# A change to a kernel

A Trainium2 kernel in Tile. Each change is traced through the code before it is run; then its result is given, and at the end why.

## The inputs

From the reference program:

~~~python
kernel_name = 'mk_seq_preln_d2_jaxref_r4_53f6dd'
~~~

The reference program's inputs, by name, type and shape:

~~~text
L0_attn_x: float32 [4, 1024, 256]
L0_attn_ln_w: float32 [256]
L0_attn_ln_b: float32 [256]
L0_attn_Wi: float32 [64, 256]
L0_attn_bi: float32 [64]
L0_attn_Wf: float32 [64, 256]
L0_attn_bf: float32 [64]
L0_attn_Wz: float32 [64, 256]
L0_attn_bz: float32 [64]
L0_attn_Wo: float32 [64, 256]
L0_attn_bo: float32 [64]
L0_attn_Wp: float32 [256, 64]
L0_attn_bp: float32 [256]
L0_ffn_w12: float32 [8, 1024, 256]
L0_ffn_w3: float32 [8, 256, 512]
L0_ffn_gate_w: float32 [8, 256]
L1_attn_Q: float32 [64, 256, 16]
L1_attn_K: float32 [64, 256, 16]
L1_attn_V: float32 [64, 256, 16]
L1_attn_W: float32 [256, 64, 16]
L1_ffn_gate_w: bfloat16 [32, 256]
L1_ffn_bias: float32 [32]
L1_ffn_W1: bfloat16 [32, 256, 128]
L1_ffn_W3: bfloat16 [32, 256, 128]
L1_ffn_W2: bfloat16 [32, 128, 256]
L1_ffn_sw1: bfloat16 [128, 256]
L1_ffn_sw3: bfloat16 [128, 256]
L1_ffn_sw2: bfloat16 [256, 128]
~~~

## The kernel

This version passes the check below. Parts that the changes do not touch are left out, as marked.

~~~python
from contextlib import ExitStack
import concourse.bass as bass
import concourse.tile as tile
from concourse import mybir
from concourse._compat import with_exitstack
from concourse.masks import make_identity
F32 = mybir.dt.float32
BF16 = mybir.dt.bfloat16
I32 = mybir.dt.int32
AF = mybir.ActivationFunctionType
ALU = mybir.AluOpType
AX = mybir.AxisListType
PSUM = bass.MemoryType.PSUM
DRAM = bass.MemoryType.DRAM
P = 128
B, S, D = 4, 1024, 256
NC_ = D // P
NT = S // P
TT = B * NT
EPS = 1e-5
# ... lines 21 to 23 left out
NQ_A = -(-(B * S - E0 * (P - 1)) // P)
NQ_1 = (B * S + E0 * (P - 1)) // P
NQT = (B * S * K0 + E0 * (P - 1)) // P
NH, DH = 16, 64
E1, I1, K1 = 32, 128, 4
CAP = 2 * (2 * 512) * K1 // E1
# ... lines 30 to 32 left out
LOWEST = -3.0e38
# ... lines 34 to 60 left out
):
    nc = tc.nc
    const = ctx.enter_context(tc.tile_pool(name="const", bufs=1))
# ... lines 64 to 68 left out
    xtp = ctx.enter_context(tc.tile_pool(name="xT", bufs=2))
# ... lines 70 to 72 left out
        for hf in range(2):
# ... lines 74 to 76 left out
    ident = const.tile([P, P], F32, name="ident")
    make_identity(nc, ident)
    eps_t = const.tile([P, 1], F32, name="eps_t")
    nc.gpsimd.memset(eps_t, EPS)
    lower = const.tile([P, P], F32, name="lower0")
# ... lines 82 to 86 left out
    ones = const.tile([P, P], F32, name="ones0")
# ... lines 88 to 90 left out
        nc.scalar.activation(r, var, AF.Sqrt, bias=eps_t)
# ... lines 92 to 94 left out
        mv = pool.tile([P, NT, 2], F32, name=f"mv_{name}", tag="ln_mv")
        for i in range(NT):
            st = pool.tile([P, 6], F32, name=f"st_{name}_{i}", tag="ln_st")
# ... lines 98 to 100 left out
    def normalized_T(pool, ps_pool, ps_tag, b, mv, r, name, evacuate, keep=None, bufs=None):
# ... lines 102 to 108 left out
                xn = pool.tile([P, D], F32, name=f"xn_{name}_{i}", tag="ln_xn", bufs=bufs)
# ... lines 110 to 120 left out
    xTs = {}
    def l3_prepare(b, sm, ps, tag, bufs):
        nm = f"l3_{b}"
        mv, r = ln_stats(sm, b, nm)
        xT = xtp.tile([P, NC_, S], F32, name=f"l3_xT{b}", tag="xT")
        normalized_T(
            sm, ps, tag, b, mv, r, nm,
            lambda c, t0, pt: nc.vector.tensor_copy(xT[:, c, t0 : t0 + 512], pt), bufs=bufs,
        )
        return xT
# ... lines 131 to 136 left out
    with ExitStack() as ph:
        wff = ph.enter_context(tc.tile_pool(name="w_ffn", bufs=1))
        rt = ph.enter_context(tc.tile_pool(name="l2_route", bufs=1))
        mid = ph.enter_context(tc.tile_pool(name="l2_mid", bufs=2))
        sm = ph.enter_context(tc.tile_pool(name="l2_small", bufs=2))
        ps_t = ph.enter_context(tc.tile_pool(name="l2_pst", bufs=2, space=PSUM))
        ps_h = ph.enter_context(tc.tile_pool(name="l2_psh", bufs=1, space=PSUM))
        ps_y = ph.enter_context(tc.tile_pool(name="l2_psy", bufs=1, space=PSUM))
# ... lines 145 to 147 left out
        NU = NT
        HT0 = NT // 2
        HS = S // 2
# ... lines 151 to 185 left out
        slots = rt.tile([P, TT, E0], F32, name="slots0")
# ... lines 187 to 204 left out
                st = sm.tile([P, 6], F32, name=f"st_{name}_{b}_{i}", tag="st", bufs=4)
# ... lines 206 to 219 left out
                    xn = sm.tile([P, D + 2], F32, name=f"xn_{name}_{b}_{i}", tag="xn", bufs=4)[:, :D]
# ... lines 221 to 236 left out
        def l1_unit(u):
# ... lines 238 to 249 left out
            xT = xtp.tile([P, 2, NC_, HS], F32, name=f"l1_xT{u}", tag="xT")
# ... lines 251 to 304 left out
            for q in range(0, HT0, 2):
# ... lines 306 to 308 left out
                for k in range(2):
                    for par in range(2):
                        rows = slice(par * N0, (par + 1) * N0)
# ... lines 312 to 319 left out
        def l2_route(u):
            tiles = tiles_of(u)
            nm = f"l2_{u}"
            var = stats(u, nm)
            rstd0(var, var, nm)
            xT = xtp.tile([P, 2, NC_, HS], F32, name=f"l2_xT{u}", tag="xT")
# ... lines 326 to 348 left out
            run = sm.tile([P, NU + 1, E0], F32, name=f"run_{u}", tag="run")
# ... lines 350 to 356 left out
            pp = ps_t.tile([P, NU, E0], F32, name=f"pos_{u}", tag="t")
# ... lines 358 to 390 left out
        def l2_count(pn, op, name):
            n = 2 * NU + 1 if op == ALU.is_le else 4 * NU
            first = 1 if op == ALU.is_le else 0
            more = sm.tile([P, D + 2], F32, name=f"more_{name}", tag="xn", bufs=4)
            more = more[:, : E0 * (n - first)].rearrange("p (e n) -> p e n", e=E0)
# ... lines 396 to 414 left out
        def l2_tiles(cum, shifts, base, skip, n, name):
# ... lines 416 to 428 left out
            step = rt.tile([P, 2, ns * E0], F32, name=f"step_{name}")
# ... lines 430 to 483 left out
        def l2_load(t, src, n):
# ... lines 485 to 492 left out
            for before in sent[n - LAG : n]:
                wait_for(i, before.name, "rows of the queue")
            return xg
        def l2_rows_T(t, xg, bank):
# ... lines 497 to 499 left out
            pt = bank[:, 0].rearrange("p (c m) -> p c m", c=NC_)
# ... lines 501 to 506 left out
        def l2_hidden(t, xgT, src):
# ... lines 508 to 520 left out
            hid = mid.tile([P, H0], F32, name=f"hid0_{t}", tag="hid")
# ... lines 522 to 524 left out
        def l2_hidden_T(t, hid):
            pt = ps_h.tile([P, H0 // P, P], F32, name=f"phT_{t}", tag="ht")
# ... lines 527 to 531 left out
        def l2_out(t, hidT, e, py):
# ... lines 533 to 537 left out
            ys = mid.tile([P, D], F32, name=f"ys0_{t}", tag="ys", bufs=4)
# ... lines 539 to 543 left out
        def l2_experts(tiles, behind):
# ... lines 545 to 550 left out
            for t in range(n + 2):
# ... lines 552 to 557 left out
                if t == T_LATE:
                    mixer.close()
                    late.append(ph.enter_context(tc.tile_pool(name="l2_psl", bufs=2, space=PSUM)))
                bank = ps_y.tile([P, 2, D], F32, name=f"pxy_{t}", tag="y")
                if t >= 2:
                    py = bank[:, 1]
                    if t >= T_LATE:
                        py = late[0].tile([P, D], F32, name=f"py_{t}", tag="py")
# ... lines 566 to 569 left out
        def l2_take(u, n, back_i, col, rows, behind_inst, pool, tag):
            b, i = tiles_of(u)[n]
            ygs = []
            for k in range(K0):
# ... lines 574 to 580 left out
                if k == 0:
                    wait_for(gather, behind_inst.name, "two gathers a step")
                ygs.append(yg)
            def add():
# ... lines 585 to 629 left out
        half = (NQT - NQ_A) // 2
        listed.append(l2_tiles(cumB, [shB1, shB2], NQ_A, 0, half, "B"))
# ... lines 632 to 644 left out
        tiles = [
# ... lines 646 to 649 left out
        with tc.manual_schedule(engines={mybir.EngineType.PE}):
            l2_experts(tiles, behind)
        later = [
# ... lines 653 to 655 left out
    l4 = ctx.enter_context(tc.tile_pool(name="l4", bufs=1, side="right"))
    l4s = ctx.enter_context(tc.tile_pool(name="l4_small", bufs=1, side="right"))
# ... lines 658 to 661 left out
    sw1_t = l4.tile([P, NC_, I1], F32, name="sw1_t")
    nc.gpsimd.dma_start(out=sw1_t, in_=s_w1)
    sw3_t = l4.tile([P, NC_, I1], F32, name="sw3_t")
    nc.gpsimd.dma_start(out=sw3_t, in_=s_w3)
    sw2_t = l4.tile([P, D], F32, name="sw2_t")
# ... lines 667 to 669 left out
    def l4_iota(name, n, step, base, channel):
        ti = l4s.tile([P, n], I32, name=f"{name}_i", tag=f"iota{n}")
        nc.gpsimd.iota(ti, pattern=[[step, n]], base=base, channel_multiplier=channel)
# ... lines 673 to 679 left out
    for b in range(B):
        nc.vector.tensor_copy(x[b][:, :, XP - 1], tok4[:, b * NT : (b + 1) * NT])
    zeros1 = l4s.tile([P, 512], F32, name="zeros1", tag="shid", bufs=2)[:, :XP]
# ... lines 683 to 690 left out
    class Scatters:
        LAG = 8
        def __init__(self, out, bound):
            self.out, self.bound, self.sent = out, bound, []
        def __call__(self, idx, src):
            i = nc.gpsimd.indirect_dma_start(
                out=self.out, out_offset=bass.IndirectOffsetOnAxis(ap=idx, axis=0),
                in_=src, in_offset=None, bounds_check=self.bound, oob_is_err=False,
            ).ins
            for before in self.sent[-self.LAG + 1 :]:
                tc.declare_no_dep(i, before, reason="different rows")
            if len(self.sent) >= self.LAG:
                wait_for(i, self.sent[-self.LAG].name, "lag")
            self.sent.append(i)
        def wait(self, i):
            for before in self.sent[-self.LAG :]:
                wait_for(i, before.name, "rows")
    to_slots = Scatters(xs_d, NSLOT - 1)
# ... lines 709 to 714 stand in the diff
        half = slice(h * HT, (h + 1) * HT)
        for i in range(h * HT, (h + 1) * HT):
# ... lines 717 to 749 stand in the diff
            selx[:, :, :E1], score, bias1_t.unsqueeze(1).to_broadcast([P, HT, E1])
        )
        top = l4s.tile([P, HT, 8], F32, name=f"top_{nm}", tag="top1")
# ... lines 753 to 758 stand in the diff
        mask = l4s.tile([P, HT, E1], F32, name=f"mask_{nm}", tag="mask1")
        nc.vector.tensor_scalar(mask, rep[:, :, :E1], LOWEST, None, ALU.is_equal)
        run = l4s.tile([P, HT + 1, E1], F32, name=f"run_{nm}", tag="run1", bufs=2)
        if runs1:
            nc.vector.tensor_copy(run[:, 0, :], runs1[-1][:, HT, :])
        else:
            nc.vector.memset(run[:, 0, :], 0.0)
# ... lines 766 to 774 stand in the diff
        nc.vector.scalar_tensor_tensor(free, pp, float(CAP), mask, ALU.is_lt, ALU.mult)
        nc.vector.tensor_mul(slot, slot, free)
        srt = l4s.tile([P, HT, 8], F32, name=f"srt_{nm}", tag="srt1")
        for q in range(HT):
            nc.vector.max(srt[:, q, :], slot[:, q, :])
        srt = srt[:, :, :K1]
        nc.vector.tensor_copy(x[b][:, half, D + 2 : D + 2 + K1], srt)
        none = l4s.tile([P, HT, K1], F32, name=f"none_{nm}", tag="none1")
        nc.vector.tensor_scalar(none, srt, 0.0, float(NSLOT + 1), ALU.is_equal, ALU.mult)
        nc.vector.tensor_add(none, none, srt)
        row = l4s.tile([P, HT, K1], I32, name=f"row_{nm}", tag="row1")
        nc.vector.tensor_scalar(row, none, 1.0, None, ALU.subtract)
# ... lines 787 to 792 stand in the diff
        nc.vector.tensor_scalar_max(gsum, gsum, 1e-12)
        nc.vector.reciprocal(gsum, gsum)
        nc.vector.tensor_mul(score, score, gsum.unsqueeze(2).to_broadcast([P, HT, E1]))
        for k in range(K1):
            eq = l4s.tile([P, HT, E1], F32, name=f"eq_{nm}_{k}", tag="eq1")
            nc.vector.tensor_tensor(
                eq, slot, srt[:, :, k : k + 1].to_broadcast([P, HT, E1]), ALU.is_equal
            )
            nc.vector.tensor_mul(eq, eq, score)
# ... lines 802 to 834 stand in the diff
        nc.vector.tensor_copy(ident_b, ident)
        mask = wat.tile([P, HT * P], F32, name="mask_a")
        nc.gpsimd.memset(mask, 0.0)
        nc.gpsimd.affine_select(
            out=mask[:, 3 * P :], in_=mask[:, 3 * P :], compare_op=ALU.is_ge, fill=-MASKED, base=0,
            pattern=[[-1, P]], channel_multiplier=1,
        )
        NW = NT * 6
        sel_i = sm.tile([NW, NT, 2, 3], I32, name="sel_i", tag="sel_i", bufs=1)
        nc.gpsimd.iota(sel_i, pattern=[[6, NT], [1, 2], [2, 3]], base=0, channel_multiplier=-1)
        sel_z = sm.tile([NW, NT, 2, 3], F32, name="sel_z", tag="sel_z", bufs=1)
        nc.vector.tensor_scalar(sel_z, sel_i, 0.0, None, ALU.is_equal)
        sel_r = sm.tile([NW, NT, 2], F32, name="sel_r", tag="sel_r", bufs=1)
        nc.vector.tensor_reduce(sel_r, sel_z, AX.X, ALU.add)
        sel = wat.tile([NW, NT, 2, DH], BF16, name="sel")
        nc.vector.tensor_copy(sel, sel_r.unsqueeze(3).to_broadcast([NW, NT, 2, DH]))
        wq_t = wat.tile([P, NC_, NH * DH], F32, name="wq_t")
        wk_t = wat.tile([P, NC_, NH * DH], F32, name="wk_t")
        wv_t = wat.tile([P, NC_, NH * DH], F32, name="wv_t")
        for cols in (slice(0, P), slice(P, NH * DH)):
            for w, src in ((wq_t, w_q), (wk_t, w_k), (wv_t, w_v)):
# ... lines 856 to 1047 stand in the diff
        mid = ph.enter_context(tc.tile_pool(name="l4_mid", bufs=2))
        ps_t = ph.enter_context(tc.tile_pool(name="l4_pst", bufs=2, space=PSUM))
        ps_h = ph.enter_context(tc.tile_pool(name="l4_psh", bufs=2, space=PSUM))
        ps_y = ph.enter_context(tc.tile_pool(name="l4_psy", bufs=2, space=PSUM))
        def l4_weights(g):
            es = slice(8 * g, 8 * g + 8)
            tiles = []
            for nm, src, shape in (
                ("w1", e_w1, [P, 8, NC_, I1]), ("w3", e_w3, [P, 8, NC_, I1]), ("w2", e_w2, [P, 8, D])
            ):
                w = wmo.tile(shape, F32, name=f"{nm}_g{g}", tag=f"{nm}_g")
                nc.gpsimd.dma_start(out=w, in_=src[:, es])
                tiles.append(w)
            return tiles
        ew = {g: l4_weights(g) for g in range(3)}
        xs_view = xs_d.rearrange("(e c p) w -> e p c w", c=CAP // P, p=P)
        def l4_load(e):
            xg = mid.tile([P, 2, XP], F32, name=f"xg_{e}", tag="xg", bufs=4)
            to_slots.wait(nc.sync.dma_start(out=xg, in_=xs_view[e]).ins)
            return xg
        def l4_rows_T(e, xg):
            for s in range(2):
                nc.vector.tensor_scalar(
                    xg[:, s, :D], xg[:, s, :D], xg[:, s, D : D + 1], xg[:, s, D + 1 : D + 2],
                    ALU.subtract, ALU.mult,
                )
            eq = mid.tile([P, 2, K1], F32, name=f"heq_{e}", tag="heq")
# ... lines 1075 to 1079 left out
            to = mid.tile([P, 2], F32, name=f"to_{e}", tag="to")
            nc.vector.tensor_reduce(to, eq, AX.X, ALU.add)
            to_i = mid.tile([P, 2], I32, name=f"to_i_{e}", tag="to_i", bufs=4)
            nc.vector.scalar_tensor_tensor(to_i, to, float(FAR), xg[:, :, XP - 1], ALU.add, ALU.add)
            pt = ps_t.tile([P, NC_, CAP], F32, name=f"ptg_{e}", tag="t")
            for c in range(NC_):
                for s in range(2):
                    nc.tensor.transpose(
                        pt[:, c, s * P : (s + 1) * P], xg[:, s, c * P : (c + 1) * P], ident
                    )
            xgT = mid.tile([P, NC_, CAP], F32, name=f"xgT_{e}", tag="xgT")
            nc.scalar.copy(xgT, pt)
            return xgT, to_i
        def l4_hidden(e, xgT):
            w1g, w3g, _ = ew[e // 8]
            p1 = ps_h.tile([P, CAP], F32, name=f"e1_{e}", tag="h1")
            p3 = ps_h.tile([P, CAP], F32, name=f"e3_{e}", tag="h3")
            for w, pq in ((w1g, p1), (w3g, p3)):
# ... lines 1098 to 1101 left out
            hid = mid.tile([P, CAP], F32, name=f"eh_{e}", tag="ehid")
            nc.scalar.activation(hid, p1, AF.Silu)
            nc.vector.tensor_mul(hid, hid, p3)
            return hid
        def l4_out(e, hid, to_i):
            py = ps_y.tile([P, 2, D], F32, name=f"ey_{e}", tag="y")
            for s in range(2):
                nc.tensor.matmul(
                    py[:, s, :], hid[:, s * P : (s + 1) * P], ew[e // 8][2][:, e % 8, :],
                    start=True, stop=True,
                )
            ys = mid.tile([P, 2, D], F32, name=f"ys_{e}", tag="ys", bufs=4)
            nc.scalar.copy(ys, py)
            for s in range(2):
                to_tokens(to_i[:, s : s + 1], ys[:, s, :])
        AHEAD = 3
        xgs = {e: l4_load(e) for e in range(AHEAD)}
        rows = {0: l4_rows_T(0, xgs.pop(0))}
        hids = {}
        for e in range(E1 + 1):
            if e + AHEAD < E1:
                xgs[e + AHEAD] = l4_load(e + AHEAD)
            if e < E1:
                xgT, to_i = rows.pop(e)
                hids[e] = l4_hidden(e, xgT), to_i
            if e + 1 < E1:
                rows[e + 1] = l4_rows_T(e + 1, xgs.pop(e + 1))
            if e >= 1:
                l4_out(e - 1, *hids.pop(e - 1))
# ... lines 1131 to 1137 stand in the diff
            to_tokens.wait(
                nc.sync.dma_start(out=yg, in_=yt_rows[t]).ins
            )
            for k in range(K1):
                nc.vector.scalar_tensor_tensor(
                    x[b][:, i, :D], yg[:, k, :], gates1[:, t, k : k + 1], x[b][:, i, :D],
                    ALU.mult, ALU.add,
                )
            nc.scalar.dma_start(out=out_view[b][:, i, :], in_=x[b][:, i, :D])
def _layout(inputs):
    import numpy as np
# ... lines 1149 to 1152 left out
    arrays = {
# ... lines 1154 to 1162 left out
        "w_q": chunks(g["L1_attn_Q"].transpose(1, 2, 0).reshape(D, NH * DH)),
        "w_k": chunks(g["L1_attn_K"].transpose(1, 2, 0).reshape(D, NH * DH)),
        "w_v": chunks(g["L1_attn_V"].transpose(1, 2, 0).reshape(D, NH * DH)),
# ... lines 1166 to 1190 left out
~~~

## The check

Each version is built for the chip and then run in the instruction-level simulator with its race detector on. The run must end, and the outputs must be finite and agree with the reference within bounds. A version can fail by a data race, a semaphore race, a deadlock, NaN or inf, wrong values, a read of memory that it has not written, or a refusal by the build. The simulator fills memory that was never written with NaN and refuses most reads of bytes that still belong to an earlier tile. Tile gives a tile its slot at its first write; tiles of one tag take their slots in the order in which the code first writes them, while other ready work may be reordered; a deadlock over slots is found when the kernel is built.

## Change 1, to the kernel above

~~~diff
--- before.py
+++ after.py
@@ -709,6 +709,19 @@
     to_tokens = Scatters(yt_d, B * S * K1 - 1)
     runs1 = []
     hid1 = {}
+    def rstd_pieces(var, name):
+        v = l4s.tile([P, NT], F32, name=f"v_{name}", tag="rs_v")[:, : var.shape[-1]]
+        nc.vector.tensor_scalar(v, var, EPS, None, ALU.add)
+        nc.vector.tensor_scalar(var, v, -0.5, None, ALU.pow)
+        t = l4s.tile([P, NT], F32, name=f"t_{name}", tag="rs_t")[:, : var.shape[-1]]
+        nc.vector.tensor_mul(t, var, var)
+        nc.vector.tensor_mul(t, t, v)
+        nc.vector.tensor_scalar(t, t, -0.5, 1.5, ALU.mult, ALU.add)
+        nc.vector.tensor_mul(var, var, t)
+    def mm2(out, lhsT, rhs, start, stop):
+        for par in range(2):
+            r = slice(par * DH, (par + 1) * DH)
+            nc.tensor.matmul(out[r], lhsT[:, r], rhs, start=start, stop=stop)
     def l4_route(b, h, sm, ps, tag):
         nm = f"l4_{b}_{h}"
         HT = NT // 2
@@ -717,33 +730,40 @@
             st = l4s.tile([P, 6], F32, name=f"st_{nm}_{i}", tag="st1")
             nc.vector.bn_stats(st, x[b][:, i, :D])
             nc.vector.bn_aggr(x[b][:, i, D : D + 2], st)
-        r = l4s.tile([P, HT], F32, name=f"r_{nm}", tag="r1")
-        nc.scalar.activation(r, x[b][:, half, D + 1], AF.Sqrt, bias=eps_t)
-        nc.vector.reciprocal(x[b][:, half, D + 1], r)
-        pts = [ps.tile([P, 512], F32, name=f"pt_{nm}_{c}", tag=tag) for c in range(NC_)]
+            if i % 2:
+                yield "dve"
+        rstd_pieces(x[b][:, half, D + 1], nm)
+        xns = []
         for i in range(h * HT, (h + 1) * HT):
             xn = sm.tile([P, D], F32, name=f"xn_{nm}_{i}", tag="ln_xn", bufs=4)
             nc.vector.tensor_scalar(
                 xn, x[b][:, i, :D], x[b][:, i, D : D + 1], x[b][:, i, D + 1 : D + 2],
                 ALU.subtract, ALU.mult,
             )
-            for c in range(NC_):
-                q = i % HT
-                nc.tensor.transpose(
-                    pts[c][:, q * P : (q + 1) * P], xn[:, c * P : (c + 1) * P], ident
-                )
+            xns.append(xn)
         xT = l4s.tile([P, NC_, 512], F32, name=f"xT_{nm}", tag="xT1")
         for c in range(NC_):
-            nc.scalar.copy(xT[:, c, :], pts[c])
+            yield "pe"
+            pt = ps.tile([P, 512], F32, name=f"pt_{nm}_{c}", tag=tag)
+            for q in range(HT):
+                nc.tensor.transpose(
+                    pt[:, q * P : (q + 1) * P], xns[q][:, c * P : (c + 1) * P], ident
+                )
+            yield "post"
+            nc.scalar.copy(xT[:, c, :], pt)
+        yield "pe"
         pl = ps.tile([P, HT, E1], F32, name=f"pl_{nm}", tag=tag)
         for q in range(HT):
             for c in range(NC_):
-                nc.tensor.matmul(
+                mm2(
                     pl[:, q, :], xT[:, c, q * P : (q + 1) * P], gate1_t[:, c, :],
-                    start=(c == 0), stop=(c == NC_ - 1),
-                )
+                    c == 0, c == NC_ - 1,
+                )
+        yield "post"
         score = l4s.tile([P, HT, E1], F32, name=f"score_{nm}", tag="score")
-        nc.scalar.activation(score, pl, AF.Sigmoid)
+        nc.scalar.activation(score, pl, AF.Exp, scale=-1.0)
+        nc.vector.tensor_scalar(score, score, 1.0, None, ALU.add)
+        nc.vector.reciprocal(score, score)
         selx = l4s.tile([P, HT, E1 + 8], F32, name=f"selx_{nm}", tag="selx")
         nc.vector.memset(selx[:, :, E1:], LOWEST)
         nc.vector.tensor_add(
@@ -753,6 +773,7 @@
         for q in range(HT):
             nc.vector.max(top[:, q, :], selx[:, q, :E1])
         nc.vector.memset(top[:, :, K1:], LOWEST)
+        yield "dve"
         rep = l4s.tile([P, HT, E1 + 8], F32, name=f"rep_{nm}", tag="rep1")
         for q in range(HT):
             nc.vector.match_replace(rep[:, q, :], top[:, q, :], selx[:, q, :], LOWEST)
@@ -766,9 +787,13 @@
         runs1.append(run)
         for q in range(HT):
             nc.vector.tensor_add(run[:, q + 1, :], run[:, q, :], mask[:, q, :])
+        yield "pe"
         pp = ps.tile([P, HT, E1], F32, name=f"pos_{nm}", tag=tag)
-        nc.tensor.matmul(pp, lower, mask, start=True, stop=False)
-        nc.tensor.matmul(pp, ones, run[:, :HT, :], start=False, stop=True)
+        for par in range(2):
+            r = slice(par * DH, (par + 1) * DH)
+            nc.tensor.matmul(pp[r], lower[:, r], mask, start=True, stop=False)
+            nc.tensor.matmul(pp[r], ones[:, r], run[:, :HT, :], start=False, stop=True)
+        yield "post"
         slot = l4s.tile([P, HT, E1], F32, name=f"slot_{nm}", tag="slot1")
         nc.vector.tensor_add(slot, pp, slot1.unsqueeze(1).to_broadcast([P, HT, E1]))
         free = l4s.tile([P, HT, E1], F32, name=f"free_{nm}", tag="free1")
@@ -787,6 +812,20 @@
         for q in range(HT):
             for k in range(K1):
                 to_slots(row[:, q, k : k + 1], x[b][:, h * HT + q, :XP])
+        hid = l4s.tile([P, 512], F32, name=f"sh_{nm}", tag="shid", bufs=2)
+        for w in (sw1_t, sw3_t):
+            yield "pe"
+            pt = ps.tile([P, 512], F32, name=f"s{0 if w is sw1_t else 1}_{nm}", tag=tag)
+            for c in range(NC_):
+                mm2(pt, w[:, c, :], xT[:, c, :], c == 0, c == NC_ - 1)
+            yield "post"
+            if w is sw1_t:
+                nc.scalar.activation(hid, pt, AF.Exp, scale=-1.0)
+                nc.vector.tensor_scalar(hid, hid, 1.0, None, ALU.add)
+                nc.vector.reciprocal(hid, hid)
+            nc.vector.tensor_mul(hid, hid, pt)
+        hid1[b, h] = hid
+        yield "dve"
         gsum = l4s.tile([P, HT], F32, name=f"gsum_{nm}", tag="gsum1")
         nc.vector.tensor_mul(score, score, mask)
         nc.vector.tensor_reduce(gsum, score, AX.X, ALU.add)
@@ -802,33 +841,57 @@
             nc.vector.tensor_reduce(
                 gates1[:, b * NT + h * HT : b * NT + (h + 1) * HT, k], eq, AX.X, ALU.add
             )
-        p1 = ps.tile([P, 512], F32, name=f"s1_{nm}", tag=tag)
-        p3 = ps.tile([P, 512], F32, name=f"s3_{nm}", tag=tag)
-        for w, pt in ((sw1_t, p1), (sw3_t, p3)):
-            for c in range(NC_):
-                nc.tensor.matmul(pt, w[:, c, :], xT[:, c, :], start=(c == 0), stop=(c == NC_ - 1))
-        hid = l4s.tile([P, 512], F32, name=f"sh_{nm}", tag="shid", bufs=2)
-        nc.scalar.activation(hid, p1, AF.Silu)
-        nc.vector.tensor_mul(hid, hid, p3)
-        hid1[b, h] = hid
     def l4_shared(b, h, ps, tag):
         hid = hid1.pop((b, h))
         for th in range(2):
+            yield "pe"
             py = ps.tile([P, 2, D], F32, name=f"sy_{b}_{h}_{th}", tag=tag)
             for tq in range(2):
                 t = 2 * th + tq
-                nc.tensor.matmul(
-                    py[:, tq, :], hid[:, t * P : (t + 1) * P], sw2_t, start=True, stop=True
-                )
+                mm2(py[:, tq, :], hid[:, t * P : (t + 1) * P], sw2_t, True, True)
+            yield "post"
             i = h * (NT // 2) + 2 * th
             nc.vector.tensor_add(x[b][:, i : i + 2, :D], py, x[b][:, i : i + 2, :D])
+    def l3_prepare_pieces(b, sm, ps, tag):
+        nm = f"l3_{b}"
+        mv = sm.tile([P, NT, 2], F32, name=f"mv_{nm}", tag="ln_mv", bufs=1)
+        for i in range(NT):
+            st = sm.tile([P, 6], F32, name=f"st_{nm}_{i}", tag="ln_st", bufs=1)
+            nc.vector.bn_stats(st, x[b][:, i, :D])
+            nc.vector.bn_aggr(mv[:, i, :], st)
+            if i % 2:
+                yield "dve"
+        rstd_pieces(mv[:, :, 1], nm)
+        xT = xtp.tile([P, NC_, S], F32, name=f"l3_xT{b}", tag="xT")
+        for g in range(NT // 4):
+            xns = []
+            for i in range(4 * g, 4 * g + 4):
+                xn = sm.tile([P, D], F32, name=f"xn_{nm}_{i}", tag="ln_xn", bufs=4)
+                nc.vector.tensor_scalar(
+                    xn, x[b][:, i, :D], mv[:, i, 0:1], mv[:, i, 1:2], ALU.subtract, ALU.mult
+                )
+                xns.append(xn)
+            for c in range(NC_):
+                yield "pe"
+                pt = ps.tile([P, 512], F32, name=f"pt_{nm}_{g}_{c}", tag=tag)
+                for q in range(4):
+                    nc.tensor.transpose(
+                        pt[:, q * P : (q + 1) * P], xns[q][:, c * P : (c + 1) * P], ident
+                    )
+                yield "post"
+                nc.vector.tensor_copy(xT[:, c, g * 512 : (g + 1) * 512], pt)
+        xTs[b] = xT
+    def drain(pieces):
+        for _ in pieces:
+            pass
     with ExitStack() as ph:
         wat = ph.enter_context(tc.tile_pool(name="w_att", bufs=1))
         sm = ph.enter_context(tc.tile_pool(name="l3_small", bufs=3))
         mid = ph.enter_context(tc.tile_pool(name="l3_mid", bufs=2))
         ps_s = ph.enter_context(tc.tile_pool(name="l3_pss", bufs=4, space=PSUM))
         ps_t = ph.enter_context(tc.tile_pool(name="l3_pst", bufs=2, space=PSUM))
-        ps_a = ph.enter_context(tc.tile_pool(name="l3_psa", bufs=2, space=PSUM))
+        ps_a = ph.enter_context(tc.tile_pool(name="l3_psa", bufs=1, space=PSUM))
+        ps_p = ph.enter_context(tc.tile_pool(name="l3_psp", bufs=1, space=PSUM))
         NP = NH // 2
         HT = NT // 2
         ident_b = wat.tile([P, P], BF16, name="ident_b")
@@ -856,192 +919,319 @@
                 nc.sync.dma_start(out=w[:, :, cols], in_=src[:, :, cols])
         wo_t = wat.tile([P, NP, D], F32, name="wo_t")
         nc.scalar.dma_start(out=wo_t, in_=w_o)
-        def l3_project(b, pair, xT, nm, w, scale):
-            t = mid.tile([P, S], F32, name=f"{nm}_{b}_{pair}", tag=nm)
-            for hf in range(2):
-                cols = slice(hf * 512, hf * 512 + 512)
-                pp = ps_s.tile([P, 512], F32, name=f"p{nm}_{b}_{pair}_{hf}", tag="s")
+        qs, ks, vs, ls, ys = {}, {}, {}, {}, {}
+        GROUPS = [(0, 1), (2, 3), (4,), (5,), (6,), (7,)]
+        NG = len(GROUPS)
+        units = [(b, p, g) for b in range(B) for p in range(NP) for g in range(NG)]
+        NU3 = len(units)
+        def parts(u):
+            tiles = GROUPS[units[u][2]]
+            return [(i, 0) for i in tiles] if len(tiles) == 2 else [(tiles[0], kc) for kc in range(2)]
+        def width(i, kc):
+            return min((i + 1) * P - kc * 512, 512)
+        def queries(b, p, hf, keys):
+            nm, w, to, scale = ("k", wk_t, ks, 1.0) if keys else ("q", wq_t, qs, -1.0 / 256.0)
+            cols = slice(hf * 512, hf * 512 + 512)
+            held = {}
+            def pe():
+                held[0] = pp = ps_p.tile([P, 512], F32, name=f"p{nm}_{b}_{p}_{hf}", tag="p")
                 for c in range(NC_):
-                    nc.tensor.matmul(
-                        pp, w[:, c, pair * P : (pair + 1) * P], xT[:, c, cols],
-                        start=(c == 0), stop=(c == NC_ - 1),
+                    mm2(
+                        pp, w[:, c, p * P : (p + 1) * P], xTs[b][:, c, cols], c == 0, c == NC_ - 1
                     )
-                nc.scalar.mul(t[:, cols], pp, scale)
-            return t
-        def l3_project_v(b, pair, xT):
-            v = mid.tile([P, NT, P], F32, name=f"v_{b}_{pair}", tag="v")
-            for hf in range(2):
-                pv = ps_s.tile([P, HT, P], F32, name=f"pv_{b}_{pair}_{hf}", tag="s")
+            def post():
+                if hf == 0:
+                    to[b, p] = mid.tile([P, S], F32, name=f"{nm}_{b}_{p}", tag=nm)
+                nc.scalar.mul(to[b, p][:, cols], held[0], scale)
+            return pe, post
+        def values(b, p, hf):
+            held = {}
+            def pe():
+                held[0] = pv = ps_p.tile([P, HT, P], F32, name=f"pv_{b}_{p}_{hf}", tag="p")
                 for q in range(HT):
                     i = hf * HT + q
                     for c in range(NC_):
-                        nc.tensor.matmul(
-                            pv[:, q, :], xT[:, c, i * P : (i + 1) * P],
-                            wv_t[:, c, pair * P : (pair + 1) * P],
-                            start=(c == 0), stop=(c == NC_ - 1),
+                        mm2(
+                            pv[:, q, :], xTs[b][:, c, i * P : (i + 1) * P],
+                            wv_t[:, c, p * P : (p + 1) * P], c == 0, c == NC_ - 1,
                         )
-                nc.vector.tensor_copy(v[:, hf * HT : (hf + 1) * HT, :], pv)
-            return v
-        def l3_scores(nm, tiles, q, k, l):
-            ps = {}
-            for i in tiles:
-                for kc in range(i // HT + 1):
-                    n = min((i + 1) * P - kc * 512, 512)
-                    for par in range(2):
-                        rows = slice(par * DH, (par + 1) * DH)
-                        t = ps_s.tile([P, 512], F32, name=f"ps_{nm}_{i}_{kc}_{par}", tag="s")
-                        nc.tensor.matmul(
-                            t[:, :n], q[rows, i * P : (i + 1) * P],
-                            k[rows, kc * 512 : kc * 512 + n], start=True, stop=True,
-                        )
-                        ps[i, kc, par] = t
-            pes = {}
-            for i in tiles:
-                kd = i // HT
-                n = (i + 1) * P - kd * 512
-                for par in range(2):
-                    m = sm.tile([P, 2], F32, name=f"nm_{nm}_{i}_{par}", tag="nm", bufs=8)
-                    for kc in range(kd):
-                        nc.vector.tensor_reduce(m[:, kc : kc + 1], ps[i, kc, par], AX.X, ALU.min)
-                    t = ps[i, kd, par]
-                    nc.vector.tensor_tensor_reduce(
-                        out=t[:, :n], in0=t[:, :n], in1=mask[:, 512 - n :], scale=1.0,
-                        scalar=-LOWEST if kd == 0 else m[:, 0:1], op0=ALU.add, op1=ALU.min,
-                        accum_out=m[:, 1:2],
-                    )
-                    for kc in range(kd + 1):
-                        w = n if kc == kd else 512
-                        pe = sm.tile(
-                            [P, 512], F32, name=f"pe_{nm}_{i}_{kc}_{par}", tag="pe", bufs=8
-                        )
-                        inst = nc.scalar.activation(
-                            pe[:, :w], ps[i, kc, par][:, :w], AF.Exp, bias=m[:, 1:2], scale=-1.0,
-                            accum_out=l[:, i, kc, par : par + 1],
-                        )
-                        pes[i, kc, par] = pe
-            paced.append(inst.ins)
-            return pes
-        flip = [0]
-        def l3_transpose(nm, tiles, pes):
-            nb = tiles[-1] + 1
-            pTs = []
-            for par in range(2):
-                pT = sm.tile([P, nb, len(tiles) * P], F32, name=f"pT_{nm}_{par}", tag=f"pT{par}")
-                for a, i in enumerate(tiles):
-                    for kc in range(i // HT + 1):
-                        n = min(i + 1 - kc * HT, HT)
-                        pt = ps_t.tile([P, HT, P], F32, name=f"pt_{nm}_{i}_{kc}_{par}", tag="t")
-                        pe = pes[i, kc, par]
-                        for j in range(n):
-                            nc.tensor.transpose(pt[:, j, :], pe[:, j * P : (j + 1) * P], ident)
-                        flip[0] = (flip[0] + 1) % 5
-                        to = pT[:, kc * HT : kc * HT + n, a * P : (a + 1) * P]
-                        if flip[0] % 2:
-                            nc.scalar.copy(to, pt[:, :n, :])
-                        else:
-                            nc.vector.tensor_copy(to, pt[:, :n, :])
-                pTs.append(pT)
-            return pTs
-        def l3_values(tiles, pTs, v, pa):
-            i0, nb = tiles[0], tiles[-1] + 1
-            for j in range(nb):
-                a = max(j - i0, 0)
-                cols = slice((i0 + a) % HT * P, ((tiles[-1]) % HT + 1) * P)
-                for par in range(2):
-                    rows = slice(par * DH, (par + 1) * DH)
-                    nc.tensor.matmul(
-                        pa[rows, cols], v[:, j, rows], pTs[par][:, j, a * P :],
-                        start=(j == 0), stop=(j == nb - 1),
-                    )
-        def l3_norm(nm, l, ys):
+            def post():
+                if hf == 0:
+                    vs[b, p] = mid.tile([P, NT, P], F32, name=f"v_{b}_{p}", tag="v")
+                nc.vector.tensor_copy(vs[b, p][:, hf * HT : (hf + 1) * HT, :], held[0])
+            return pe, post
+        wbs, wTs = {}, {}
+        def norm_parts(b, p):
+            l = ls.pop((b, p))
+            nm = f"{b}_{p}"
             nc.vector.tensor_add(l[:, HT:, 0, :], l[:, HT:, 0, :], l[:, HT:, 1, :])
-            w = sm.tile([P, NT, 2], F32, name=f"rl_{nm}", tag="rl", bufs=2)
+            w = sm.tile([P, NT, 2], F32, name=f"rl_{nm}", tag="rl", bufs=1)
             nc.vector.reciprocal(w, l[:, :, 0, :])
-            wb = sm.tile([P, NT, 3, 2], BF16, name=f"wb_{nm}", tag="wb", bufs=2)
+            wbs[0] = wb = sm.tile([P, NT, 3, 2], BF16, name=f"wb_{nm}", tag="wb", bufs=1)
             for part in range(3):
                 nc.vector.tensor_copy(wb[:, :, part, :], w)
                 if part < 2:
                     nc.vector.tensor_sub(w, w, wb[:, :, part, :])
-            pw = ps_t.tile([NW, P], BF16, name=f"pw_{nm}", tag="t")
-            nc.tensor.transpose(pw, wb.rearrange("p i a b -> p (i a b)"), ident_b)
-            wT = sm.tile([NW, P], BF16, name=f"wT_{nm}", tag="wT", bufs=2)
-            nc.vector.tensor_copy(wT, pw)
-            for hf in range(2):
-                pb = ps_t.tile([P, HT, P], F32, name=f"pb_{nm}_{hf}", tag="t")
+        def norm_T(b, p):
+            held = {}
+            def pe():
+                held[0] = pw = ps_p.tile([NW, P], BF16, name=f"pw_{b}_{p}", tag="p")
+                nc.tensor.transpose(pw, wbs[0].rearrange("p i a b -> p (i a b)"), ident_b)
+            def post():
+                wTs[0] = wT = sm.tile([NW, P], BF16, name=f"wT_{b}_{p}", tag="wT", bufs=1)
+                nc.vector.tensor_copy(wT, held[0])
+            return pe, post
+        def norm(b, p, hf):
+            held = {}
+            def pe():
+                held[0] = pb = ps_p.tile([P, HT, P], F32, name=f"pb_{b}_{p}_{hf}", tag="p")
                 for q in range(HT):
                     nc.tensor.matmul(
-                        pb[:, q, :], sel[:, hf * HT + q].rearrange("k a m -> k (a m)"), wT,
+                        pb[:, q, :], sel[:, hf * HT + q].rearrange("k a m -> k (a m)"), wTs[0],
                         start=True, stop=True,
                     )
-                y = ys[hf]
-                nc.vector.tensor_mul(y, y, pb.rearrange("p q m -> p (q m)"))
-        def l3_out(b, y):
+            def post():
+                y = ys[b, p][:, hf * 512 : (hf + 1) * 512]
+                nc.vector.tensor_mul(y, y, held[0].rearrange("p q m -> p (q m)"))
+            return pe, post
+        def l3_out(b, ps, tag):
+            y = [ys.pop((b, p)) for p in range(NP)]
             for i in range(NT):
-                po = ps_s.tile([P, D], F32, name=f"pz_{b}_{i}", tag="s")
-                for pair in range(NP):
-                    nc.tensor.matmul(
-                        po, y[pair][:, i * P : (i + 1) * P], wo_t[:, pair, :],
-                        start=(pair == 0), stop=(pair == NP - 1),
-                    )
+                yield "pe"
+                po = ps.tile([P, D], F32, name=f"pz_{b}_{i}", tag=tag)
+                for p in range(NP):
+                    mm2(po, y[p][:, i * P : (i + 1) * P], wo_t[:, p, :], p == 0, p == NP - 1)
+                yield "post"
                 nc.vector.scalar_tensor_tensor(
                     x[b][:, i, :D], po, 0.0625, x[b][:, i, :D], ALU.mult, ALU.add
                 )
-        paced = []
-        GROUPS = [(0, 1), (2, 3), (4,), (5,), (6,), (7,)]
-        units = [(b, p, g) for b in range(B) for p in range(NP) for g in range(len(GROUPS))]
-        qs, ks, vs, ls, ys, pas, pes, pTs = {}, {}, {}, {}, {}, {}, {}, {}
-        def project(b, p, what):
-            if what == 0:
-                qs[b, p] = l3_project(b, p, xTs[b], "q", wq_t, -1.0 / 256.0)
-            elif what == 1:
-                ks[b, p] = l3_project(b, p, xTs[b], "k", wk_t, 1.0)
+        sps, ms, pes, pts, pTs, pas = {}, {}, {}, {}, {}, {}
+        def scores(u, k):
+            b, p, g = units[u]
+            i, kc = parts(u)[k]
+            n = width(i, kc)
+            for par in range(2):
+                rows = slice(par * DH, (par + 1) * DH)
+                t = ps_s.tile([P, 512], F32, name=f"ps_{b}_{p}_{i}_{kc}_{par}", tag="s")
+                nc.tensor.matmul(
+                    t[:, :n], qs[b, p][rows, i * P : (i + 1) * P],
+                    ks[b, p][rows, kc * 512 : kc * 512 + n], start=True, stop=True,
+                )
+                sps[u, k, par] = t
+        def minimum(u, k, par):
+            b, p, g = units[u]
+            i, kc = parts(u)[k]
+            n = width(i, kc)
+            t = sps[u, k, par]
+            if (u, i, par) not in ms:
+                ms[u, i, par] = sm.tile([P, 2], F32, name=f"nm_{b}_{p}_{i}_{par}", tag="nm", bufs=8)
+            m = ms[u, i, par]
+            if kc < i // HT:
+                nc.vector.tensor_reduce(m[:, 0:1], t, AX.X, ALU.min)
             else:
-                vs[b, p] = l3_project_v(b, p, xTs[b])
-        for what in range(3):
-            project(0, 0, what)
-        n = len(units)
-        added = []
-        for u in range(n + 2):
-            if 1 <= u <= len(later):
-                added.append(later[u - 1](paced[-1], sm))
-            if 3 <= u < len(later) + 3:
-                added.pop(0)()
-            if u < n:
-                b, p, g = units[u]
-                if b > 0 and p == 0 and g in (2, 4):
-                    l4_route(b - 1, g // 2 - 1, sm, ps_t, "t")
-                if b > 0 and p == 4 and g in (0, 2):
-                    l4_shared(b - 1, g // 2, ps_s, "s")
+                nc.vector.tensor_tensor_reduce(
+                    out=t[:, :n], in0=t[:, :n], in1=mask[:, 512 - n :], scale=1.0,
+                    scalar=-LOWEST if kc == 0 else m[:, 0:1], op0=ALU.add, op1=ALU.min,
+                    accum_out=m[:, 1:2],
+                )
+        def exps(u, k, par):
+            b, p, g = units[u]
+            i, kc = parts(u)[k]
+            n = width(i, kc)
+            pes[u, k, par] = pe = sm.tile(
+                [P, 512], F32, name=f"pe_{b}_{p}_{i}_{kc}_{par}", tag="pe", bufs=8
+            )
+            inst = nc.scalar.activation(
+                pe[:, :n], sps.pop((u, k, par))[:, :n], AF.Exp, bias=ms[u, i, par][:, 1:2],
+                scale=-1.0, accum_out=ls[b, p][:, i, kc, par : par + 1],
+            )
+            if kc == i // HT:
+                ms.pop((u, i, par))
+            return inst.ins
+        def transposes(u, k):
+            b, p, g = units[u]
+            i, kc = parts(u)[k]
+            pts[u] = [
+                ps_t.tile([P, HT, 2, DH], F32, name=f"pt_{b}_{p}_{i}_{kc}_{r}", tag="t")
+                for r in range(2)
+            ]
+            for j in range(width(i, kc) // P):
+                for par in range(2):
+                    for r in range(2):
+                        rows = slice(r * DH, (r + 1) * DH)
+                        nc.tensor.transpose(
+                            pts[u][r][:, j, par, :],
+                            pes[u, k, par][rows, j * P : (j + 1) * P], ident[rows, rows],
+                        )
+            for par in range(2):
+                pes.pop((u, k, par))
+        def transposed_out(u, k):
+            b, p, g = units[u]
+            tiles = GROUPS[g]
+            i, kc = parts(u)[k]
+            n = width(i, kc) // P
+            if k == 0:
+                pTs[u] = sm.tile(
+                    [P, tiles[-1] + 1, 2, len(tiles) * P], F32, name=f"pT_{b}_{p}_{g}", tag="pT",
+                    bufs=2,
+                )
+            a = i - tiles[0]
+            for r in range(2):
+                to = pTs[u][:, kc * HT : kc * HT + n, :, a * P + r * DH : a * P + (r + 1) * DH]
+                copy = nc.vector.tensor_copy if r else nc.scalar.copy
+                copy(to, pts[u][r][:, :n])
+            pts.pop(u)
+        def weighted(u, blocks):
+            b, p, g = units[u]
+            tiles = GROUPS[g]
+            i0, nb = tiles[0], tiles[-1] + 1
+            hf = i0 // HT
+            if blocks[0] == 0 and i0 % HT == 0:
+                pas[0] = ps_a.tile([P, 512], F32, name=f"pa_{b}_{p}_{hf}", tag="a")
+            for j in blocks:
+                a = max(j - i0, 0)
+                cols = slice((i0 + a) % HT * P, (tiles[-1] % HT + 1) * P)
+                for par in range(2):
+                    rows = slice(par * DH, (par + 1) * DH)
+                    nc.tensor.matmul(
+                        pas[0][rows, cols], vs[b, p][:, j, rows], pTs[u][:, j, par, a * P :],
+                        start=(j == 0), stop=(j == nb - 1),
+                    )
+        def weighted_out(u):
+            b, p, g = units[u]
+            tiles = GROUPS[g]
+            hf = tiles[0] // HT
+            pTs.pop(u)
+            if tiles[-1] % HT == HT - 1:
+                if hf == 0:
+                    ys[b, p] = mid.tile([P, S], F32, name=f"y_{b}_{p}", tag="y", bufs=NP + 2)
+                nc.scalar.copy(ys[b, p][:, hf * 512 : (hf + 1) * 512], pas[0])
+        class Beside:
+            def __init__(self):
+                self.jobs, self.job, self.next = [], None, None
+            def step(self):
+                if self.job is None:
+                    if not self.jobs:
+                        return
+                    self.job = self.jobs.pop(0)
+                try:
+                    self.next = next(self.job)
+                except StopIteration:
+                    self.job = self.next = None
+            def piece(self):
+                if self.next != "pe":
+                    return None
+                return self.step, self.step
+            def tick(self):
+                if self.next != "pe":
+                    self.step()
+        beside = Beside()
+        for what in range(2):
+            for hf in range(2):
+                for f in queries(0, 0, hf, what == 1):
+                    f()
+        for hf in range(2):
+            for f in values(0, 0, hf):
+                f()
+        def run_steps():
+            added, pending = [], []
+            inst = None
+            for s in range(NU3 + 2):
+                su = s if s < NU3 else None
+                tu = s - 1 if 1 <= s <= NU3 else None
+                vu = s - 2 if s >= 2 else None
+                pair, g = divmod(s, NG)
+                b, p = divmod(pair, NP)
+                here, before = (b, p), divmod(pair - 1, NP)
+                ahead = divmod(pair + 1, NP)
+                if g == 2 and p == 0 and 0 < b < B:
+                    beside.jobs.append(l3_out(b - 1, ps_p, "p"))
+                    beside.jobs.append(l4_route(b - 1, 0, sm, ps_p, "p"))
+                if (g, p) == ((2, 0) if b else (0, 4)) and b + 1 < B:
+                    beside.jobs.append(l3_prepare_pieces(b + 1, sm, ps_p, "p"))
+                if g == 2 and p == 0 and 0 < b < B:
+                    beside.jobs.append(l4_route(b - 1, 1, sm, ps_p, "p"))
+                    beside.jobs += [l4_shared(b - 1, h, ps_p, "p") for h in range(2)]
+                side = []
+                more = ahead[0] < B
                 if g == 0:
-                    ls[b, p] = sm.tile([P, NT, 2, 2], F32, name=f"l_{b}_{p}", tag="l")
-                pes[u] = l3_scores(f"{b}_{p}", GROUPS[g], qs[b, p], ks[b, p], ls[b, p])
-                if p == NP - 2 and g == 0 and b + 1 < B:
-                    xTs[b + 1] = l3_prepare(b + 1, sm, ps_t, "t", 4)
-                nb, np_ = divmod(b * NP + p + 1, NP)
-                if 2 <= g <= 4 and nb < B:
-                    project(nb, np_, g - 2)
-            if 1 <= u <= n:
-                b, p, g = units[u - 1]
-                pTs[u - 1] = l3_transpose(f"{b}_{p}_{g}", GROUPS[g], pes.pop(u - 1))
-            if u >= 2:
-                b, p, g = units[u - 2]
-                tiles = GROUPS[g]
-                hf = tiles[0] // HT
-                if tiles[0] % HT == 0:
-                    pas[hf] = ps_a.tile([P, 512], F32, name=f"pa_{b}_{p}_{hf}", tag="a")
-                l3_values(tiles, pTs.pop(u - 2), vs[b, p], pas[hf])
-                if tiles[-1] % HT == HT - 1:
-                    if hf == 0:
-                        ys[b, p] = mid.tile([P, S], F32, name=f"y_{b}_{p}", tag="y", bufs=NP)
-                    nc.scalar.copy(ys[b, p][:, hf * 512 : (hf + 1) * 512], pas[hf])
-                if g == len(GROUPS) - 1:
-                    y = ys[b, p]
-                    l3_norm(f"{b}_{p}", ls[b, p], [y[:, :512], y[:, 512:]])
-                    if p == NP - 1:
-                        l3_out(b, [ys[b, pp] for pp in range(NP)])
-                        if b == B - 1:
-                            for h in range(2):
-                                l4_route(b, h, sm, ps_t, "t")
+                    side = ["beside", "beside", norm_T(*before) if pair else None]
+                elif g == 1:
+                    side = [norm(*before, hf) for hf in range(2)] if pair else []
+                elif g == 2:
+                    side = [queries(*ahead, 0, False) if more else None, "beside"]
+                elif g == 3:
+                    side = [queries(*ahead, 1, False), queries(*ahead, 0, True)] if more else []
+                elif g == 4:
+                    side = [queries(*ahead, 1, True), values(*ahead, 0)] if more else []
+                else:
+                    side = [values(*ahead, 1) if more else None, "beside"]
+                side += [None] * (3 - len(side))
+                def matmuls(k):
+                    piece = side[k]
+                    if piece == "beside":
+                        piece = beside.piece()
+                    if piece is not None:
+                        piece[0]()
+                        pending.append(piece[1])
+                def readers():
+                    while pending:
+                        pending.pop(0)()
+                if tu is not None:
+                    transposes(tu, 0)
+                readers()
+                if tu is not None:
+                    transposed_out(tu, 0)
+                if su is not None:
+                    if g == 0:
+                        ls[here] = sm.tile([P, NT, 2, 2], F32, name=f"l_{b}_{p}", tag="l")
+                    scores(su, 0)
+                if tu is not None:
+                    transposes(tu, 1)
+                if su is not None:
+                    scores(su, 1)
+                    minimum(su, 0, 0)
+                    minimum(su, 1, 0)
+                if tu is not None:
+                    transposed_out(tu, 1)
+                if su is not None:
+                    exps(su, 0, 0)
+                    exps(su, 1, 0)
+                    minimum(su, 0, 1)
+                    minimum(su, 1, 1)
+                matmuls(0)
+                nb = GROUPS[units[vu][2]][-1] + 1 if vu is not None else 0
+                cut = nb // 2 if side[2] is not None else nb
+                if cut:
+                    weighted(vu, range(cut))
+                readers()
+                if su is not None:
+                    exps(su, 0, 1)
+                    inst = exps(su, 1, 1)
+                if g == 0 and pair:
+                    norm_parts(*before)
+                matmuls(1)
+                if nb > cut:
+                    weighted(vu, range(cut, nb))
+                if side[2] is not None:
+                    readers()
+                    matmuls(2)
+                if vu is not None:
+                    weighted_out(vu)
+                beside.tick()
+                if 1 <= s <= len(later):
+                    added.append(later[s - 1](inst, sm))
+                if 3 <= s < len(later) + 3:
+                    added.pop(0)()
+            while pending:
+                pending.pop(0)()
+        with tc.manual_schedule():
+            run_steps()
+        while beside.jobs or beside.job is not None:
+            beside.step()
+        drain(l3_out(B - 1, ps_s, "s"))
+        for h in range(2):
+            drain(l4_route(B - 1, h, sm, ps_t, "t"))
     taken.close()
     with ExitStack() as ph:
         wmo = ph.enter_context(tc.tile_pool(name="w_moe", bufs=3))
@@ -1131,7 +1321,7 @@
             if e % 8 == 7 and e // 8 + 3 < E1 // 8:
                 ew[e // 8 + 3] = l4_weights(e // 8 + 3)
         for h in range(2):
-            l4_shared(B - 1, h, ps_y, "y")
+            drain(l4_shared(B - 1, h, ps_y, "y"))
         for t in range(TT):
             b, i = divmod(t, NT)
             yg = mid.tile([P, K1, D], F32, name=f"yg_{t}", tag="yg", bufs=4)
~~~

### Trace

1. The hunks, in order.
- `rstd_pieces` (tags `rs_v`, `rs_t`) and `mm2` are added; `mm2` splits a matmul into output partitions 0-63 and 64-127.
- `l4_route` becomes a generator yielding "dve", "pe" and "post". Its two `pts` tiles become one `pt` per chunk. Sigmoid and Silu become Exp, add and reciprocal. The shared hidden moves ahead of the gates.
- `l4_shared` becomes a generator; `l3_prepare_pieces` and `drain` are added.
- PSUM pools: `ps_a` goes from 2 to 1 buffer, and `ps_p` is new with 1 buffer, tag "p".
- The attention body is rewritten as `run_steps` under `tc.manual_schedule()`, with a `Beside` job queue.
- The final `l4_shared` calls are drained.

2. PSUM space. `ps_s` 4 + `ps_t` 2 + `ps_a` 1 + `ps_p` 1 = 8 banks. The `pt` tiles `[P, HT, 2, DH]` F32 are 4·2·64·4 = 2048 bytes, one bank each. This fits.

3. Do the half-array matmuls collide in a bank? `mm2` writes `out[r]`: same bank, different quadrants, different column tiles. The Trainium skill (PSUM page) says column tiles may share a bank on disjoint partitions, while different row tiles may not. `transposes` reads rows 0-63 or 64-127, which are row tiles, but writes `pts[u][r]`, one tile per `r`. `scores` also has one tile per `par`. Each row tile has its own bank, so this closes.

4. Accumulation flags. In `mm2` each half starts with `start=(c == 0)`, and the zero region is the bank times the quadrants written, so the other half is untouched. In `pl`, q=1 clears only bits of the finished q=0. `weighted` starts at `j == 0` of each group, after the previous group of that bank has finished. Closed.

5. Operands and arithmetic. `rstd_pieces` does add, pow and one Newton step `1.5 - 0.5·v·r²` on SBUF. `x·1/(1+exp(-x))` is Silu. Each VectorE instruction of the new posts takes at most one PSUM tensor. `ident[rows, rows]` is a 64×64 identity at the matching start partition. Nothing found.

6. How does `Beside` move? `piece()` returns `self.step, self.step` when `self.next == "pe"`. The first call emits the matmuls and leaves `next = "post"`; the second sits in `pending`. `tick()` does `if self.next != "pe": self.step()`, so it also steps when `next` is "post". Can `tick` run between the two? For g = 2, `side = [queries(...), "beside"]`, padded so that `side[2]` is None. After `matmuls(1)` the `readers()` under `if side[2] is not None:` is skipped, and `beside.tick()` follows at once. So `tick` emits the post, and the stale `step` stays in `pending`. g = 5 does the same.

7. Effect of the stale step. The next pipeline step runs `transposes(tu, 0)` and then `readers()`. The stale step now starts the following "pe" piece, leaving `next = "post"`, with nothing in `pending` for that post. Call this tile X, in the single "p" slot. X's post can come only from that step's closing `tick()`, since `piece()` returns None on "post".

8. What else uses "p" meanwhile? After g = 5, the g = 0 step reaches `norm_T`, whose PE transpose waits for X to be read. X's post comes in `tick()`, while `norm_T`'s post comes in the next step. No engine has an instruction ahead of X's post that depends on `norm_T`, so no cycle forms there.
After g = 2, the g = 3 step runs `matmuls(0)` with `queries(*ahead, 1, False)`. Its matmul into `pp` waits on PE for X's release. Then the unconditional `readers()` emits its post, `nc.scalar.mul(to[b, p][:, cols], held[0], scale)`, on ACT. Only later does `tick()` emit X's post. If X's reader is on VectorE, it can run while PE and ACT wait: the earlier VectorE work needs scores and transposes that are placed on PE before `pp`. If X's reader is on ACT, it stands behind the `mul`. Does that case occur?

9. Job trace for b = 0. At p=4, g=2, `l3_prepare_pieces(1)` is queued; that tick yields the first "dve". The ticks at g=3, 4, 5 yield three more, and p=5, g=0 reaches "pe". p=5, g=2: chunk 0 and its post. p=5, g=3: chunk 1 is X; its post is `nc.vector.tensor_copy`, so it survives. p=5, g=5 and p=6, g=0 do the last two chunks, and the job ends.

10. Job trace for b = 1. At p=0, g=2, `l3_out(0)`, `l4_route(0, 0)`, and others are queued; the tick brings `l3_out` to "pe". Its tiles go: i=0 at p=0 g=5; i=1 at p=1 g=0; i=2 at p=1 g=2; i=3 at p=1 g=3; i=4 at p=1 g=5; i=5 at p=2 g=0; i=6 at p=2 g=2; i=7 at p=2 g=3. All posts are VectorE `scalar_tensor_tensor`, so each passes, and the generator ends in that last tick.
`l4_route(0, 0)` starts at p=2, g=4 (dve) and goes on at g=5 (dve). p=3, g=0 does `rstd_pieces` and the `xns`, ending at "pe" for c=0.

11. p=3, g=2: `matmuls(1)` emits the c=0 transposes. `tick` emits `nc.scalar.copy(xT[:, 0, :], pt)` and stops at "pe" for c=1; a stale step remains.
p=3, g=3: `readers()` runs it, so the c=1 transposes into `pt` become X. `more` holds, as `ahead` is (1, 4). Then, in emission order:
- PE: the matmul of `queries` into `pp`, tag "p", needs X's slot.
- ACT: `nc.scalar.mul(... held[0] ...)` needs that `pp`.
- ACT, later, from `tick()`: `nc.scalar.copy(xT[:, 1, :], pt)`, the only reader of X.

12. Could ordering freedom save it? `with tc.manual_schedule():` without an engine list wraps `run_steps()`, in contrast to the expert phase's `engines={mybir.EngineType.PE}`; ACT is therefore taken in code order. With ACT kept in code order, the `mul` precedes the copy. The `pp` write waits for the copy, the `mul` waits for `pp`, and the copy waits behind the `mul`. With `bufs=1` there is no second slot. The cycle closes.

13. Remaining places. `ps_a` with one buffer: `pa` for the next half is first written one step after `weighted_out` copies the previous half, so it is safe. `ys` with `NP + 2` buffers holds eight finished tiles through `l3_out` while the next batch begins; `l3_out` ends at p=2, g=3 and releases them, tight but before the failure in any case. The SBUF total cannot be formed, because pool sizes are left out.

14. Weighing. Banks, flags and arithmetic closed. The certain fault is the slot cycle on tag "p" at b=1, p=3, g=3, independent of timing and met when slots are assigned. An SBUF overflow cannot be excluded but has no printed support. The forecast is a deadlock, most likely found at build.

Verdict before the run: it deadlocks (chance of passing: 6 in 100).

### Result

The version deadlocked.

~~~text
DeadlockException: Deadlock detected!
Tile pq_1_4_1_10952 (needed by I-10953, InstMatmult from kernel.py::724) is waiting for a slot of tag 'p' of pool 'l3_psp' (bufs=1); all of that tag's slots are held by pt_l4_0_0_1_10918.
If the tiles on a line above must be live at the same time, raise bufs= for their tag or give some of them another tag.
  line 1377, in kernel: with tile.TileContext(nc) as tc:
~~~

## Trying a fix

Steps 6, 7, 11 and 12 found it: `pq_1_4_1_10952` waits for the one "p" slot held by `pt_l4_0_0_1_10918`, whose reader follows. `tick` must leave a "post" to `pending`; extra pieces at g=3 and g=4 must keep `l3_out` ahead of the `NP + 2` buffers of `ys`.

~~~diff
--- before.py
+++ after.py
@@ -1124,5 +1124,5 @@
                 return self.step, self.step
             def tick(self):
-                if self.next != "pe":
+                if self.next not in ("pe", "post"):
                     self.step()
         beside = Beside()
@@ -1163,6 +1163,8 @@
                 elif g == 3:
                     side = [queries(*ahead, 1, False), queries(*ahead, 0, True)] if more else []
+                    side = side + ["beside"]
                 elif g == 4:
                     side = [queries(*ahead, 1, True), values(*ahead, 0)] if more else []
+                    side = side + ["beside"]
                 else:
                     side = [values(*ahead, 1) if more else None, "beside"]
~~~

Every "p" tile is now read before the next is written. Four pieces a pair would leave `l4_shared` unfinished when the next batch queues `l3_out`, and the eleventh `ys` would wait for later matmuls; six finish in time. At g=1 no piece is added, since its `readers()` would run the second `norm` before `weighted_out`. No buffer is added. Remaining risks are the SBUF total and left-out tags, neither shown in full. Chance of passing: 77 in 100.

The patched version was refused by the build.

~~~text
DOES NOT COMPILE: (TensorScalarPtr: I-7395)Source Kernel "kernel:"File "kernel.py",line 715 [INTERNAL_ERROR] [NCC_IXCG864] ISA check failed
 6# 0x0000558A6D33959B in bin/walrus_driver
[cut]
~~~

### A second try, on top of the first

The first fault is gone: Tile now builds the schedule, and the back end reaches an instruction that the deadlock had hidden. The message names a `TensorScalarPtr`, I-7395, at line 715 with NCC_IXCG864, "ISA check failed"; its tail is cut and gives no field. The first hunk starts at 709, so `def rstd_pieces` is 712 and line 715 is `nc.vector.tensor_scalar(var, v, -0.5, None, ALU.pow)`, added by the change. Line 714 has the same form with `ALU.add` and is not named, so `ALU.pow` is the likely offender. No other printed line uses it. The repair is to supply v to the power -0.5 without VectorE's `pow` and without bringing `AF.Sqrt` back. Exp of -0.5 times Ln does that, and the Skill's ScalarE page lists a set holding both functions.

~~~diff
--- before.py
+++ after.py
@@ -713,5 +713,6 @@
         v = l4s.tile([P, NT], F32, name=f"v_{name}", tag="rs_v")[:, : var.shape[-1]]
         nc.vector.tensor_scalar(v, var, EPS, None, ALU.add)
-        nc.vector.tensor_scalar(var, v, -0.5, None, ALU.pow)
+        nc.scalar.activation(var, v, AF.Ln)
+        nc.scalar.activation(var, var, AF.Exp, scale=-0.5)
         t = l4s.tile([P, NT], F32, name=f"t_{name}", tag="rs_t")[:, : var.shape[-1]]
         nc.vector.tensor_mul(t, var, var)
~~~

`v` is positive, since `EPS` is added to a variance, so Ln is finite and Exp yields the inverse root. The Newton step that follows still has `v` and removes most of the table error. Both instructions read and write SBUF in fp32, and their emission order adds no slot wait. Remaining risks are that the refusal came from another property of the line, that a further refusal or wrong value was hidden behind it, or a race. Chance of passing: 75 in 100.

The patched version passed the check.

The run confirms both patches together: no deadlock, no refusal, values within bounds; the patched version was not run on a chip. The `tick` edit cures the slot fault. The refusal is cured by replacing the instruction, though no run isolates `ALU.pow` as its offending property. The need for the extra pieces at g=3 and g=4 rests on counting the jobs in the code. Given up is the VectorE-only start of the inverse root, now Ln and Exp on ScalarE.

## Why change 1 failed

With one slot, a tile's reader has to be emitted before the next tile's reader wherever both readers share an engine that is kept in code order, as under the bare `manual_schedule()` here. That follows from the code and the first message. Before the change, `l4_route` emitted matmuls and readers in one call, from a pool of two buffers, so no queued call could fall a yield behind. The second fault's rule comes from its message: an instruction that schedules can still be refused by the back end's ISA check.

On a chip. The build stops while the instructions are being ordered, so no program exists and nothing reaches a chip.

The trace in hindsight. The forecast of a deadlock was right, and by the real cause. Steps 6 and 11 decided it: the late step, then the c=1 transposes with no reader queued.

Step 9 is false in its schedule. "At p=4, g=2, `l3_prepare_pieces(1)` is queued" should be p=4, g=0, from `(0, 4)` as (g, p). The job reaches its first "pe" at the p=4, g=4 tick. Its chunks run at p=4 g=5, p=5 g=0, p=5 g=2 and p=5 g=3, so it ends at p=5, g=3. All its readers are vector copies, so the conclusion survives.

Step 5's "Nothing found" missed the line with `ALU.pow` in `rstd_pieces`, which the back end refused once the deadlock was gone. Its arithmetic was not the objection.

Step 12 partly infers what a bare `manual_schedule()` covers; the message agrees. Step 13's count for `ys` covers b=1 only. Its SBUF doubt is settled for the patched version, which keeps the change's pools and buffers and passed.

To carry over. When matmuls and their reader are split into generator steps sharing a one-slot PSUM tag, check that every place that advances the generator keeps each queued reader call paired with its own tile, and that no instruction that waits for the tag's next tile precedes it on the same engine. Check separately that the back end accepts each new instruction.
